# A change to a kernel

A Trainium2 kernel in raw Bass. Each change is traced through the code before it is run; then its result is given, and at the end why.

## The inputs

From the reference program:

~~~python
kernel_name = 'mk_xattn_ffn_d2_seqx_r8_52d185'
~~~

The reference program's inputs, by name, type and shape:

~~~text
x: float32 [4, 256, 256]
ctx_512: float32 [4, 256, 64]
mask_SxS2_bk1: bool [256, 256]
mask_BxS2_bf0: bool [4, 256]
L0_xattn_Wq: float32 [2048, 256]
L0_xattn_w_kc_q: float32 [16, 128, 192]
L0_xattn_w_kc_kv: float32 [16, 128, 64]
L0_xattn_W_qr: float32 [16, 192, 64]
L0_xattn_W_kr: float32 [16, 64, 64]
L0_xattn_Wo: float32 [256, 2048]
L0_ffn_w_fc: float32 [1024, 256]
L0_ffn_w_proj: float32 [256, 1024]
L1_xattn_Wq: float32 [64, 64]
L1_xattn_bq: float32 [64]
L1_xattn_Wk: float32 [64, 64]
L1_xattn_bk: float32 [64]
L1_ffn_w_router: float32 [256]
L1_ffn_b_router: float32 []
L1_ffn_norm1_w: float32 [256]
L1_ffn_wv: float32 [256, 256]
L1_ffn_bv: float32 [256]
L1_ffn_wo: float32 [256, 256]
L1_ffn_norm2_w: float32 [256]
L1_ffn_w_gate: float32 [256, 704]
L1_ffn_w_up: float32 [256, 704]
L1_ffn_w_down: float32 [704, 256]
~~~

## The kernel

This version passes the check below. Parts that the changes do not touch are left out, as marked.

~~~python
from contextlib import ExitStack
import concourse.bass as bass
from concourse import mybir
ALU = mybir.AluOpType
ACT = mybir.ActivationFunctionType
AX = mybir.AxisListType.X
F32 = mybir.dt.float32
F32R = mybir.dt.float32r
BF16 = mybir.dt.bfloat16
U16 = mybir.dt.uint16
U8 = mybir.dt.uint8
ABSMAX = bass.bass_isa.ReduceOp.absmax
P = 128
B, S, D = 4, 256, 256
TOK = B * S
NT = TOK // P
DK = D // P
H, K, DC, DCQ, R = 16, 128, 64, 192, 64
PAIRS = H // 2
RT = 2 * DCQ // P
CH = 512
FF0 = 4 * D
FT0 = FF0 // P
FF1 = 704
FT1 = -(-FF1 // P)
HK1 = 64
FP8_MAX = 448.0
MASKED = -1.5e38
NUNIT = 2 * B
SLOTS = 12
OUT_BANK = (0, 7, 2, 1)
AHEAD = 4
PREPS = 4
# ... lines 34 to 41 stand in the diff
GROUPS = 2 * PAIRS
STEP = SLOTS // 2
UNIT_AT = {0: 0, 1: 1, 3: 2, 4: 3}
TURN_AFTER = 3
CONTEXT_AT = 17
LAST = STEP * (GROUPS - 1) + CONTEXT_AT + 3
LAST_PAIR = SLOTS * PAIRS
PREP_AT = (1, 5, 7, 11)
SCALE_AT = LAST_PAIR - SLOTS + 3
CAST_AT = LAST_PAIR - 1
def unit_at(s):
    n, k = s // STEP - 2, UNIT_AT.get(s % STEP)
    return 4 * n + k if k is not None and 0 <= n < GROUPS else None
def batch_at(s):
    n, late = divmod(s - CONTEXT_AT, STEP // 2)
    return n if late == 0 and 0 <= n < B * PAIRS else None
def last_pair_at(s):
    n, late = divmod(s - LAST_PAIR - 7, STEP // 2)
    return n if late == 0 and 0 <= n < B else None
HALF = DCQ // 2
Q_BANK = (0, 1, 3, 4, 5, 6)
PIECE = 512
W8_PIECES = 2 * DK * FF0 // PIECE
C_WQ = 0
C_KCQ = C_WQ + 2 * D
C_KCKV = C_KCQ + 2 * DCQ
C_WO = C_KCKV + 2 * DC
C_QR = C_WO + 2 * D
C_KR = C_QR + 2 * DCQ
# ... lines 71 to 81 left out
def build(nc, x, ctx_t, ctx_n, blob, const_a, const_b, wq1_t, wk1_t, attn_mask, key_mask,
          w_fc_t, w_proj_t, small, w_router, wv_t, wo, w_gate, w_up, w_down, out):
    with ExitStack() as ctx:
        def sb(name, shape, dt=F32):
            return ctx.enter_context(nc.sbuf_tensor(name, shape, dt))
        def sem(name):
            return ctx.enter_context(nc.semaphore(name))
# ... lines 89 to 151 left out
        wgu_high = sb("wgu_high", [P, DK, 2 * FF1], F32R)
        wgu_rest = sb("wgu_rest", [P, DK, 2 * FF1], F32R)
        tail_all = sb("tail_all", [P, 2 * 2 * RT * CH])
        qk1 = sb("qk1", [P, NT, S])
        mbias = sb("mbias", [P, NT, S])
        wd = sb("wd", [P, FT1, D])
        wr = sb("wr", [P, D])
        with ExitStack() as attention_only:
# ... lines 160 to 166 left out
            mA = early("mA", [P, 2, S], U8)
            mK = early("mK", [P, B, S], U8)
            wqk1 = early("wqk1", [HK1, 2, HK1])
        weights_only.close()
        wd_high = sb("wd_high", [P, FT1, D], F32R)
        wd_rest = sb("wd_rest", [P, FT1, D], F32R)
        gated_hi = sb("gated_hi", [P, FT1, CH], F32R)
        gated_lo = sb("gated_lo", [P, FT1, CH], F32R)
# ... lines 175 to 190 left out
        wg = blobs[:, 0:DK * FF1].rearrange("p (a b) -> p a b", a=DK)
        wu = blobs[:, DK * FF1:2 * DK * FF1].rearrange("p (a b) -> p a b", a=DK)
# ... lines 193 to 195 left out
        bank = [ctx.enter_context(nc.psum_tensor(f"bank{i}", [P, 512], F32)) for i in range(8)]
# ... lines 197 to 200 left out
        d_x, d_ca, d_cb, d_ctx, d_small, d_mask = (sem(n) for n in
                                                    ("d_x", "d_ca", "d_cb", "d_ctx", "d_small", "d_mask"))
# ... lines 203 to 211 left out
        norm_ready, gate_done = sem("norm_ready"), sem("gate_done")
        turned = sem("turned")
        turned_copied = sem("turned_copied")
        qk_ready, qk_copied = sem("qk_ready"), sem("qk_copied")
        kv_turned, kv_ready, kva_ready = (sem(n) for n in ("kv_turned", "kv_ready", "kva_ready"))
        prep_ready, w1_high, w1_parts = sem("prep_ready"), sem("w1_high"), sem("w1_parts")
        wqk_ready = sem("wqk_ready")
        wkvo_ready = sem("wkvo_ready")
        turned_high = sem("turned_high")
        rot_ready, joined = sem("rot_ready"), sem("joined")
        ctx1_here, q_ready = sem("ctx1_here"), sem("q_ready")
        u_ready, u_copied = sem("u_ready"), sem("u_copied")
        scores_ready, max_ready, probs_ready = sem("scores_ready"), sem("max_ready"), sem("probs_ready")
        probsT_ready, probsT_copied = sem("probsT_ready"), sem("probsT_copied")
        sum_turned, normed, pv_ready, cT_copied = sem("sum_turned"), sem("normed"), sem("pv_ready"), sem("cT_copied")
        attn_ready, x1_ready = sem("attn_ready"), sem("x1_ready")
        wmax_ready, wmax_turned, wdiag_ready = sem("wmax_ready"), sem("wmax_turned"), sem("wdiag_ready")
        wmax_here, wscale_ready, wcast_ready, w8_ready = (sem(n) for n in
                                                         ("wmax_here", "wscale_ready", "wcast_ready", "w8_ready"))
        pad_ready, turned_max, cast_ready = sem("pad_ready"), sem("turned_max"), sem("cast_ready")
        everywhere = sem("everywhere")
        inv_ready, v_ready, x8_ready = sem("inv_ready"), sem("v_ready"), sem("x8_ready")
        m_ready = sem("m_ready")
        x8T_ready, x8T_copied = sem("x8T_ready"), sem("x8T_copied")
        z_ready, z_copied = sem("z_ready"), sem("z_copied")
        hscale_ready = sem("hscale_ready")
        square_ready, h8_ready = sem("square_ready"), sem("h8_ready")
        z2_ready, step_ready = sem("z2_ready"), sem("step_ready")
        mlp_ready, x2_ready = sem("mlp_ready"), sem("x2_ready")
# ... lines 241 to 247 stand in the diff
        h2_ready = sem("h2_ready")
        gate_ready, silu_ready, act_ready = sem("gate_ready"), sem("silu_ready"), sem("act_ready")
        down_ready, y_ready, base_ready = sem("down_ready"), sem("y_ready"), sem("base_ready")
        base_added, shifted_ready = sem("base_added"), sem("shifted_ready")
        v_first, shift3_ready = sem("v_first"), sem("shift3_ready")
        gated_high, gated_low = sem("gated_high"), sem("gated_low")
        wd_rounded, wd_low, down_taken = sem("wd_rounded"), sem("wd_low"), sem("down_taken")
        ident = ca[:, A_ID:A_ID + P]
        cosq = cb[:, B_CQ:B_CQ + RT * S].rearrange("p (r s) -> p r s", r=RT)
        sinq = cb[:, B_SQ:B_SQ + RT * S].rearrange("p (r s) -> p r s", r=RT)
        def w_view(f, start, n, parts=2):
            return wb[f % NBLOB][:, start:start + parts * n].rearrange("p (h n) -> p h n", h=parts)
        def w1_parts_of(w, i, folded):
            heads = folded[:, 0:2 * DCQ].rearrange("p (h u n) -> p h u n", h=2, u=2)
            shared = w[:, i, 2 * P:3 * P].rearrange("p (u h n) -> p h u n", u=2, h=2)
            return ((w[:, i, 0:2 * P].rearrange("p (h u n) -> p h u n", h=2, u=2), heads[:, :, :, 0:DC]),
                    (shared, heads[:, :, :, DC:HALF]))
        def w8_piece(j):
            half, lo = j // (W8_PIECES // 2), j % (W8_PIECES // 2) * PIECE
            dst = (wfc8, wpr8)[half][:].rearrange("p a b -> p (a b)")
            return half, (wst, wst2)[half][:, lo:lo + PIECE], dst[:, lo:lo + PIECE], \
                bf_m[:].rearrange("p a t -> p (a t)")[:, j % 4 * PIECE:(j % 4 + 1) * PIECE]
        def q_bank(m):
            return bank[Q_BANK[m]] if m < QSTEPS else pq
        def rots(n):
            return rot_low[n % 2][:], rot_up[:], rot_z[n % 2][:]
        def hbuf(t):
            return h_rows[:, t, :]
        def atbuf(t):
            return at_rows[:, t, :]
        def res_bank(t):
            return bank[t]
        def vo_bank(i):
            return (bank[1][:, 0:D], bank[3][:, 0:D], bank[1][:, D:2 * D])[i]
        def silu(n):
            return tails[0][:, n % 2, 0, :]
        def gatedT(ft):
            return [tails[0][:, 0, 1, :], tails[0][:, 0, 2, :], tails[0][:, 1, 1, :], tails[0][:, 1, 2, :],
                    tails[1][:, 0, 0, :], tails[1][:, 0, 1, :]][ft][0:rows_of(ft), :]
        def rows_of(ft):
            return min(P, FF1 - ft * P)
        def gate_bank(n):
            return bank[2 * GATE_PAIR[n]]
        def up_bank(n):
            return bank[2 * GATE_PAIR[n] + (n % FT1 < FT1 - 1)]
        def down_bank(t):
            return bank[DOWN_BANK[t]]
# ... lines 295 to 301 stand in the diff
            x_v = x.rearrange("(t p) d -> p t d", p=P)
            sp.dma_start(xs[:, 0:4, :], x_v[:, 0:4, :]).then_inc(d_x, 16)
            sp.dma_start(xs[:, 4:8, :], x_v[:, 4:8, :]).then_inc(d_x2, 16)
            sp.dma_start(ident, const_a[:, 0:A_CN]).then_inc(d_id, 16)
            sp.dma_start(wb[0][:, 0:C_KCKV], blob[0][:, 0:C_KCKV]).then_inc(d_first, 16)
            sp.dma_start(cb[:], const_b).then_inc(d_cb, 16)
            sp.dma_start(wb[0][:, C_KCKV:BLOB], blob[0][:, C_KCKV:BLOB]).then_inc(d_blob[0], 16)
            sp.dma_start(ca[:, A_CN:CA], const_a[:, A_CN:CA]).then_inc(d_ca, 16)
            sp.dma_start(ctxn, ctx_n.rearrange("(t p) d -> p t d", p=P)).then_inc(d_ctx, 16)
            sp.dma_start(wb[1], blob[1]).then_inc(d_blob[1], 16)
            sp.dma_start(sm[:], small).then_inc(d_small, 16)
            sp.wait_ge(turned, 4)
            sp.dma_start(wst.rearrange("p (k f) -> p k f", k=DK),
                         w_fc_t.rearrange("(k p) f -> p k f", p=P)).then_inc(d_fc, 16)
            sp.wait_ge(kv_ready, 1)
            sp.dma_start(wst2.rearrange("p (k f) -> p k f", k=FT0),
                         w_proj_t.rearrange("(k p) f -> p k f", p=P)).then_inc(d_pr, 16)
            for f in range(NBLOB, PAIRS):
                sp.wait_ge(prep_ready, PREPS * (f - NBLOB + 1))
                sp.dma_start(wb[f % NBLOB], blob[f]).then_inc(d_blob[f % NBLOB], 16)
            sp.wait_ge(prep_ready, PREPS * PAIRS)
            sp.dma_start(wg, w_gate.rearrange("(k p) f -> p k f", p=P)).then_inc(d_gate, 16)
            sp.dma_start(wu, w_up.rearrange("(k p) f -> p k f", p=P)).then_inc(d_gate, 16)
            sp.wait_ge(scores_ready, NUNIT * PAIRS)
            sp.dma_start(ctx1[:], ctx_t).then_inc(ctx1_here, 16)
            sp.dma_start(wqk1[:, 0, :], wq1_t).then_inc(d_wqk1, 16)
            sp.dma_start(wqk1[:, 1, :], wk1_t).then_inc(d_wqk1, 16)
            sp.dma_start(mA[:], attn_mask.rearrange("(a p) s -> p a s", p=P)).then_inc(d_mask, 16)
            sp.dma_start(mK[:].rearrange("p b s -> p (b s)"),
                         key_mask.rearrange("(o b) s -> o (b s)", o=1).to_broadcast([P, TOK])).then_inc(d_mask, 16)
# ... lines 332 to 334 left out
            full = FF1 // P
            sp.dma_start(wd[:, 0:full, :],
                         w_down[0:full * P, :].rearrange("(k p) f -> p k f", p=P)).then_inc(d_ffn1, 16)
            sp.dma_start(wd[0:FF1 - full * P, full, :], w_down[full * P:FF1, :]).then_inc(d_ffn1, 16)
# ... lines 339 to 344 left out
        def _(pool):
            steps = [0]
            def in_order(ins):
                steps[0] += 1
                ins.then_inc(pool_step, 1)
                pool.wait_ge(pool_step, steps[0])
# ... lines 351 to 373 left out
            kt = bf_m[:].rearrange("p a t -> p (a t)").bitcast(F32)[:, 0:NT * DC].rearrange("p (b a d) -> p b a d", b=B, a=2)
            cx = ctxn.rearrange("p (b a) d -> p b a d", b=B)
            kv_rows = kva[:]
            ka = kv_rows.rearrange("p (b a) d -> p b a d", b=B)
# ... lines 378 to 380 left out
            for a in range(2):
                pool.tensor_tensor(ka[:, :, a, :], cx[:, :, a, :], cosn[:, a, :].unsqueeze(1).to_broadcast([P, B, DC]),
                                   ALU.mult)
                for lo, other in ((0, hd), (hd, 0)):
                    ins = pool.tensor_tensor(kt[:, :, a, lo:lo + hd], cx[:, :, a, other:other + hd],
                                             sinn[:, a, lo:lo + hd].unsqueeze(1).to_broadcast([P, B, hd]), ALU.mult)
            in_order(ins)
            pool.tensor_tensor(kv_rows, kv_rows, kt.rearrange("p b a d -> p (b a) d"), ALU.add).then_inc(kva_ready, 1)
            join(0, 0)
            join(0, 1)
            join(0, 2)
            join(1, 0)
            join(1, 1)
            join(1, 2)
            for s in range(SLOTS, LAST + 1):
                m = s // 2
                if unit_at(s - 1) is not None:
                    norm_probs(unit_at(s - 1))
                if s % 2 == 1 and m < ALLQ:
                    join(m // RT, m % RT)
            pool.wait_ge(d_small, 16)
            pool.wait_ge(rot_ready, ALLQ)
            for k in range(DK):
                in_order(pool.memset(bvb[:, k, :], 1.0))
                ins = pool.tensor_scalar(bvb[:, k, :], bvb[:, k, :], sm[:, M_BV + k:M_BV + k + 1], None, ALU.mult)
            ins.then_inc(bvb_ready, 1)
            pool.wait_ge(d_mask, 32)
            in_order(pool.tensor_scalar(ktmp[:].rearrange("p (b s) -> p b s", b=B), mK[:], MASKED, None,
                                        ALU.mult))
# ... lines 410 to 428 stand in the diff
                    .then_inc(wgu_low, 1)
            def powers(n, gr, a, o):
                lo, hi = gr * NT // 2, (gr + 1) * NT // 2
                power(n, a[:, lo:hi], minus_half[:, lo:hi], o[:, lo:hi])
            def shifted_tiles(gr):
                pool.wait_ge(vo_copied, 3)
                pool.wait_ge(square_ready, NT)
                for t in range(gr * NT // 2, (gr + 1) * NT // 2):
                    pool.wait_ge(norm_ready, NT + t + 1)
                    pool.tensor_tensor(atbuf(t), xn[:, t, :], bvo, ALU.add).then_inc(shifted_ready, 1)
            powers(4, 0, c_ve, c_y)
            powers(5, 0, c_ve, c_y)
            powers(6, 0, c_q, c_y1)
            shifted_tiles(0)
            powers(7, 0, c_ve, c_y)
            powers(8, 1, c_ve, c_y)
            powers(9, 1, c_ve, c_y)
            powers(10, 1, c_q, c_y1)
            shifted_tiles(1)
            powers(11, 1, c_ve, c_y)
            pool.wait_ge(norm_ready, 2 * NT)
            pool.wait_ge(h2_ready, NT)
            for gr in range(2):
                lo, hi = gr * NT // 2, (gr + 1) * NT // 2
                pool.tensor_tensor(qk1[:, lo:hi, :], xs[:, lo:hi, :], xn[:, lo:hi, :], ALU.add).then_inc(base_ready, 1)
        @block.scalar
        def _(act):
            def turned_copy(first, dst, done, parts):
                for n, i in enumerate(parts):
# ... lines 458 to 474 left out
            for t in range(4, NT):
                act.activation(xn[:, t, :], xs[:, t, :], ACT.Identity, bias=negmean[:, t:t + 1],
                               scale=rstd[:, t:t + 1]).then_inc(norm_ready, 1)
# ... lines 478 to 493 left out
            for s in range(SLOTS, LAST + 1):
# ... lines 495 to 519 left out
                if slot - 1 in (PREP_AT[0], PREP_AT[2]) and f + 1 < PAIRS:
                    fold_copy(f + 1, PREP_AT.index(slot - 1))
                n = batch_at(s)
                if n is not None:
                    g, b = n // B, n % B
                    act.wait_ge(pv_ready, n + 1)
                    act.copy(cT[:, g, b * S:(b + 1) * S], pV[b % 2][:, 0:S]).then_inc(cT_copied, 1)
                if 0 <= s - CAST_AT < W8_PIECES:
                    j = s - CAST_AT
                    half, src, _, step = w8_piece(j)
                    act.wait_ge(wscale_ready, 1)
                    if j >= 4:
                        act.wait_ge(w8_ready, j - 3)
                    act.activation(step, src, ACT.Abs, scale=wsi20[:, half:half + 1])
                    act.activation(src, src, ACT.Copy, scale=wsi[:, half:half + 1]).then_inc(wcast_ready, 1)
            def step_size(t):
                if t:
                    act.wait_ge(v_ready, t)
                else:
                    act.wait_ge(v_first, 1)
                act.activation(steps_x[:, t, :], xn[:, t, :], ACT.Abs, scale=2.0 ** 20).then_inc(m_ready, 1)
            def round_gate(i):
                act.wait_ge(d_gate, 32)
                w, cols = wgu_parts[i]
                act.copy(wgu_high[:, :, cols], w).then_inc(wgu_rounded, 1)
            def qk_copy(b):
                act.wait_ge(qk_ready, 4 + b + 1)
                act.activation(qk1[:, 2 * b:2 * b + 2, :].rearrange("p a s -> p (a s)"), bank[QK_BANK[b]][:], ACT.Copy,
                               scale=float(HK1) ** -0.5).then_inc(qk_copied, 1)
            def x8T_copies(c):
                act.wait_ge(x8T_ready, c + 1)
                for k in range(DK):
                    act.copy(x8T[:, k, c * CH:(c + 1) * CH],
                             bank[4 + 2 * c + k][:].bitcast(BF16)[:, 0:CH]).then_inc(x8T_copied, 1)
            def z_square(n):
                c, ft = n // FT0, n % FT0
# ... lines 556 to 561 stand in the diff
                    n = 2 * i + c
                    act.wait_ge(qk_ready, n + 1)
                    act.activation(proj1[:, i, c * CH:(c + 1) * CH], bank[4 + n][0:HK1, :], ACT.Identity,
                                   bias=sm[0:HK1, M_BQ + i:M_BQ + i + 1]).then_inc(qk_copied, 1)
            for k in range(DK):
                act.wait_ge(vo_ready, k + 1)
                act.activation(wvo[:, k, :], vo_bank(k), ACT.Copy,
                               scale=sm[:, M_N1 + k:M_N1 + k + 1]).then_inc(vo_copied, 1)
            act.wait_ge(vo_ready, 3)
            act.copy(bvo, vo_bank(2)).then_inc(vo_copied, 1)
            step_size(0)
            step_size(1)
            step_size(2)
            step_size(3)
            step_size(4)
            step_size(5)
            round_gate(0)
            round_gate(1)
            x8T_copies(0)
            step_size(6)
            step_size(7)
            round_gate(2)
            round_gate(3)
            x8T_copies(1)
            for n in range(2 * FT0):
                z_square(n)
            act.wait_ge(hscale_ready, 1)
            act.wait_ge(w8_ready, W8_PIECES)
            act.wait_ge(mbias_ready, 1)
            act.wait_ge(z2_ready, 2 * FT0)
            for t in range(NT):
# ... lines 593 to 599 left out
                ins = act.activation(m, r, ACT.Copy, scale=sc[:, 1:2])
# ... lines 601 to 604 left out
                act.activation(v, r, ACT.Copy, scale=sc[:, 0:1]).then_inc(square_ready, 1)
# ... lines 606 to 614 left out
            for p, k in wd_parts:
                act.copy(wd_high[p, k, :], wd[p, k, :]).then_inc(wd_rounded, 1)
            softmax(0)
            def norm_rows(c):
                act.wait_ge(shift3_ready, c + 1)
                for t in range(4 * c, 4 * c + 4):
                    act.activation(xn[:, t, :], xs[:, t, :], ACT.Identity, bias=negmean[:, t:t + 1],
                                   scale=rstd[:, t:t + 1]).then_inc(norm_ready, 1)
            def tail_copy(c):
                for k in range(DK):
                    act.wait_ge(turned, 6 + 4 * c + k + 1)
                    act.activation(tail_hi[:, k, :], bank[4 + 2 * c + k][:], ACT.Copy,
                                   scale=sm[:, M_N2 + k:M_N2 + k + 1]).then_inc(tail_high, 1)
            norm_rows(0)
            turned_copy(4, tailT, turned_copied, (0, 1))
            def h_squares(c):
                for t in range(4 * c, 4 * c + 4):
                    act.wait_ge(h_ready, t + 1)
                    act.activation(mbias[:, t, :], hbuf(t), ACT.Square, accum_out=ssq[:, t:t + 1]).then_inc(ssq_ready, 1)
# ... lines 634 to 636 left out
            def silus(n):
                m = rows_of(n % FT1)
                act.wait_ge(gate_ready, n + 1)
                if n >= 2:
                    act.wait_ge(act_ready, n - 1)
                act.activation(silu(n)[P - m:P, :], gate_bank(n)[0:m, :], ACT.Silu).then_inc(silu_ready, 1)
            def high_part(n):
                c, ft = n // FT1, n % FT1
                act.wait_ge(act_ready, n + 1)
                if c:
                    act.wait_ge(down_ready, 4)
                act.copy(gated_hi[0:rows_of(ft), ft, :], gatedT(ft)).then_inc(gated_high, 1)
# ... lines 649 to 677 left out
        def _(dve):
            steps = [0]
            def in_order(ins):
                steps[0] += 1
                ins.then_inc(dve_step, 1)
                dve.wait_ge(dve_step, steps[0])
# ... lines 684 to 696 left out
            def normalise(t):
                return dve.tensor_scalar(xn[:, t, :], xs[:, t, :], mv[:, t, 0:1], rstd[:, t:t + 1],
                                         ALU.subtract, ALU.mult)
            def w1_low(f, i):
                dve.wait_ge(w1_high, 2 * f + i + 1)
                for (to, src), (high, _) in zip(w1_parts_of(w1[f % 2][1], i, fold_bank(f, i)),
                                                w1_parts_of(w1[f % 2][0], i, fold_bank(f, i))):
                    ins = dve.tensor_tensor(to, src, high.bitcast(F32), ALU.subtract)
                ins.then_inc(w1_parts, 1)
            def turned_low(i):
                dst = (i % 2, slice((i // 2) * CH, (i // 2 + 1) * CH))
                dve.wait_ge(turned_high, i + 1)
                dve.tensor_tensor(xnT[1][:, dst[0], dst[1]], bank[4 + i][:], xnT[0][:, dst[0], dst[1]].bitcast(F32),
                                  ALU.subtract).then_inc(turned_copied, 1)
# ... lines 711 to 770 left out
            for s in range(SLOTS, LAST + 1):
# ... lines 772 to 807 left out
                if 0 <= s - CAST_AT - 1 < W8_PIECES:
# ... lines 809 to 811 left out
                    in_order(dve.scalar_tensor_tensor(out=src, in0=step, scalar=1.5 * 2.0 ** 14, in1=src,
                                                      op0=ALU.max, op1=ALU.subtract))
                    dve.scalar_tensor_tensor(out=dst, in0=step, scalar=1.5 * 2.0 ** 14, in1=src,
                                             op0=ALU.max, op1=ALU.subtract).then_inc(w8_ready, 1)
# ... lines 816 to 818 left out
            in_order(x1_tiles(B - 2))
            for t in range(NT - 2):
                dve.bn_aggr(mv[:, t, :], stats[:, t, :])
            dve.wait_ge(attn_ready, B)
            dve.tensor_tensor(xs[:, NT - 2:NT, :].rearrange("p t d -> p (t d)"), bank[OUT_BANK[B - 1]][:],
                              xs[:, NT - 2:NT, :].rearrange("p t d -> p (t d)"), ALU.add).then_inc(x1_ready, 1)
            dve.wait_ge(x1_ready, B)
# ... lines 826 to 837 left out
            dve.tensor_tensor(spread[:, 0, :], spread[:, 0, :], mean, ALU.subtract)
            in_order(dve.tensor_tensor(spread[:, 1, :], mean, spread[:, 1, :], ALU.subtract))
# ... lines 840 to 856 left out
            for t in range(NT):
                dve.wait_ge(m_ready, t + 1)
                in_order(dve.scalar_tensor_tensor(out=xn[:, t, :], in0=steps_x[:, t, :], scalar=1.5 * 2.0 ** 14,
                                                  in1=xn[:, t, :], op0=ALU.max, op1=ALU.subtract))
                dve.scalar_tensor_tensor(out=x8[:, t, :], in0=steps_x[:, t, :], scalar=1.5 * 2.0 ** 14, in1=xn[:, t, :],
                                         op0=ALU.max, op1=ALU.subtract).then_inc(x8_ready, 1)
            for n in range(2 * FT0):
                c, ft = n // FT0, n % FT0
                dve.wait_ge(z_ready, n + 1)
                dve.tensor_scalar(relu[:, ft, c * CH:(c + 1) * CH], bank[n % 4][:], 0.0, 0.0, ALU.max, ALU.max,
# ... lines 867 to 895 left out
            def gate_scores(gr):
                for t in range(*groups[gr]):
                    dve.scalar_tensor_tensor(out=xn[:, t, :], in0=xs[:, t, :], scalar=mv[:, t, 0:1], in1=qk1[:, t, :],
                                             op0=ALU.subtract, op1=ALU.mult).then_inc(gate_done, 1)
            def mask_scores(gr):
# ... lines 901 to 903 left out
                for t in range(lo, hi):
                    ins = dve.scalar_tensor_tensor(out=xn[:, t, :], in0=xn[:, t, :], scalar=rstd[:, t:t + 1],
                                                   in1=mbias[:, t, :], op0=ALU.mult, op1=ALU.add)
# ... lines 907 to 915 left out
                    dve.scalar_tensor_tensor(out=xs[:, t, :], in0=xn[:, t, :], scalar=c_r[:, t:t + 1],
                                             in1=xs[:, t, :], op0=ALU.mult, op1=ALU.add).then_inc(x3_ready, 1)
            def x3_statistics(gr):
                lo, hi = groups[gr]
                for t in range(lo, hi):
                    dve.wait_ge(x3_ready, t + 1)
                    ins = dve.bn_stats(stats[:, t, :], xs[:, t, :])
                in_order(ins)
                aggregate(5 + 4 * gr, lo, hi)
                in_order(dve.reciprocal(c_q[:, lo:hi], c_ve[:, lo:hi]))
                in_order(dve.tensor_tensor(c_q[:, lo:hi], c_q[:, lo:hi], mv[:, lo:hi, 1], ALU.mult))
                dve.tensor_scalar(c_q[:, lo:hi], c_q[:, lo:hi], 1e-6, None, ALU.add).then_inc(variance_ready, 1)
            def norm_tiles(gr):
                lo, hi = groups[gr]
                newton(5 + 4 * gr, rstd, lo, hi)
                for t in range(lo, hi):
                    normalise(t).then_inc(norm_ready, 1)
            def h_tile(t):
                dve.wait_ge(res_ready, t + 1)
                dve.wait_ge(shifted_ready, t + 1)
                dve.scalar_tensor_tensor(out=hbuf(t), in0=res_bank(t)[:, 0:D], scalar=r1[:, t:t + 1],
                                         in1=atbuf(t), op0=ALU.mult, op1=ALU.add).then_inc(h_ready, 1)
            def h_square(gr):
                lo, hi = groups[gr]
                dve.wait_ge(ssq_ready, hi)
                dve.tensor_scalar(c_ve[:, lo:hi], ssq[:, lo:hi], 1.0 / D, 1e-6, ALU.mult,
                                  ALU.add).then_inc(variance_ready, 1)
            def h2_tiles(gr):
                lo, hi = groups[gr]
# ... lines 945 to 950 stand in the diff
                                         op0=ALU.max, op1=ALU.subtract).then_inc(step_ready, 1)
            def h8_second(t):
                dve.wait_ge(step_ready, t + 1)
                dve.scalar_tensor_tensor(out=h8[:, :, t * P:(t + 1) * P],
                                         in0=hm[t % 3].rearrange("p (f s) -> p f s", f=FT0), scalar=1.5 * 2.0 ** 14,
                                         in1=hv[t % 3].rearrange("p (f s) -> p f s", f=FT0),
                                         op0=ALU.max, op1=ALU.subtract).then_inc(h8_ready, 1)
            def h8_tile(t):
                h8_first(t)
                h8_second(t)
            dve.wait_ge(z2_ready, 2 * FT0)
            dve.wait_ge(mbias_ready, 1)
            in_order(dve.tensor_scalar(hv[0].rearrange("p (f s) -> p f s", f=FT0), relu[:, :, 0:P], sc[:, 0:1], None,
                                       ALU.mult))
            for t in range(3):
                h8_tile(t)
            x2_tile(0)
            h8_tile(3)
            x2_tile(1)
            h8_tile(4)
            x2_tile(2)
            in_order(x2_tile(3))
            aggregate(4, 0, half)
            dve.wait_ge(mbias_ready, 1)
            dve.wait_ge(qk_copied, 6)
            gate_scores(0)
            mask_scores(0)
            largest(0)
            h8_tile(5)
            x3_sums(0)
            x3_statistics(0)
            x2_tile(4)
            newton(5, rstd, 0, half)
            dve.scalar_tensor_tensor(out=negmean[:, 0:half], in0=mv[:, 0:half, 0], scalar=-1.0, in1=rstd[:, 0:half],
                                     op0=ALU.mult, op1=ALU.mult).then_inc(shift3_ready, 1)
            h8_tile(6)
            x2_tile(5)
            dve.wait_ge(variance_ready, 6)
            newton(6, r1, 0, half, of=(c_q, c_y1))
            h_tile(0)
            h8_first(7)
            for t in range(1, half):
                h_tile(t)
# ... lines 994 to 999 stand in the diff
            def tail_lows(c):
                for k in range(DK):
                    dve.wait_ge(tail_high, 2 * c + k + 1)
                    dve.scalar_tensor_tensor(out=tail_lo[:, k, :], in0=bank[4 + 2 * c + k][:],
                                             scalar=sm[:, M_N2 + k:M_N2 + k + 1], in1=tail_hi[:, k, :].bitcast(F32),
# ... lines 1005 to 1019 stand in the diff
                m = rows_of(ft)
                dve.wait_ge(silu_ready, n + 1)
                dve.tensor_tensor(gatedT(ft), up_bank(n)[P - m:P, :], silu(n)[P - m:P, :],
                                  ALU.mult).then_inc(act_ready, 1)
            def low_part(n):
                c, ft = n // FT1, n % FT1
                m = rows_of(ft)
                dve.wait_ge(gated_high, n + 1)
                dve.tensor_tensor(gated_lo[0:m, ft, :], gatedT(ft), gated_hi[0:m, ft, :].bitcast(F32),
                                  ALU.subtract).then_inc(gated_low, 1)
            def add_base(t):
                dve.tensor_tensor(hbuf(t), hbuf(t), xs[:, t, :], ALU.add).then_inc(base_added, 1)
            def routes():
                dve.wait_ge(d_router, 16)
                for t in range(NT):
                    ins = dve.scalar_tensor_tensor(out=wst2[:, t * D:(t + 1) * D], in0=xn[:, t, :], scalar=1.0,
                                                   in1=wr[:], op0=ALU.mult, op1=ALU.mult,
                                                   accum_out=score[:, t:t + 1])
                in_order(ins)
                in_order(dve.tensor_scalar(routed[:], score[:], sm[:, M_BR:M_BR + 1], 0.0, ALU.add, ALU.is_gt))
            def take(t):
                dve.wait_ge(down_ready, t + 1)
                dve.wait_ge(base_added, t + 1)
                dve.tensor_tensor(hbuf(t), down_bank(t)[:, 0:D], hbuf(t), ALU.add).then_inc(down_taken, 1)
            def choose(t):
                dve.wait_ge(down_taken, t + 1)
                dve.wait_ge(base_ready, t // half + 1)
                dve.copy_predicated(qk1[:, t, :], routed[:, t:t + 1].to_broadcast([P, D]), hbuf(t))\
                    .then_inc(y_ready, 1)
            gated(0)
            x3_statistics(1)
            gated(1)
            newton(9, rstd, half, NT)
            dve.scalar_tensor_tensor(out=negmean[:, half:NT], in0=mv[:, half:NT, 0], scalar=-1.0, in1=rstd[:, half:NT],
                                     op0=ALU.mult, op1=ALU.mult).then_inc(shift3_ready, 1)
            dve.wait_ge(variance_ready, 10)
            newton(10, r1, half, NT, of=(c_q, c_y1))
            gated(2)
            gated(3)
            low_part(0)
            low_part(1)
# ... lines 1061 to 1066 stand in the diff
            h_square(1)
            low_part(4)
            low_part(5)
            dve.wait_ge(variance_ready, 11)
            newton(11, r2, half, NT)
            h2_tiles(1)
            for t in range(half):
                add_base(t)
            tail_lows(1)
            for t in range(half):
                take(t)
            routes()
            gated(6)
            choose(0)
            choose(1)
            gated(7)
            low_part(6)
            choose(2)
            choose(3)
            gated(8)
            low_part(7)
            for t in range(half, NT):
                add_base(t)
            gated(9)
            low_part(8)
            gated(10)
            low_part(9)
            low_part(10)
            gated(11)
# ... lines 1096 to 1100 left out
        def _(pe):
# ... lines 1102 to 1207 left out
            def context(n):
                b = n % B
# ... lines 1210 to 1220 left out
            def project_ahead(n):
                t, f = n // (PAIRS - 1), n % (PAIRS - 1)
                if f == 0:
                    pe.wait_ge(cT_copied, B * (PAIRS - 1) + t // 2 + 1 - B)
# ... lines 1225 to 1234 left out
            def project_last(i):
                pe.wait_ge(cT_copied, B * (PAIRS - 1) + i + 1)
# ... lines 1237 to 1261 left out
            for s in range(SLOTS, LAST + 1):
# ... lines 1263 to 1273 left out
                if slot in PREP_AT and f + 1 < PAIRS:
                    prep(f + 1, PREP_AT.index(slot))
# ... lines 1276 to 1298 left out
            project_last(B - 1)
            pe.wait_ge(x1_ready, B)
# ... lines 1301 to 1323 left out
            def expand(n):
                c, ft = n // FT0, n % FT0
                if ft == 0:
# ... lines 1327 to 1329 left out
                for k in range(DK):
                    ins = pe.matmul(bank[n % 4][:], wfc8[:, k, ft * P:(ft + 1) * P],
# ... lines 1332 to 1349 left out
            pe.wait_ge(bvb_ready, 1)
# ... lines 1351 to 1373 left out
            for b in range(1, B):
# ... lines 1375 to 1377 left out
            def contract(t):
                pe.wait_ge(h8_ready, t + 1)
                if t >= 2:
                    pe.wait_ge(x2_ready, t - 1)
                for ft in range(FT0):
                    ins = pe.matmul(bank[6 + t % 2][:, 0:D], h8[:, ft, t * P:(t + 1) * P], wpr8[:, ft, :],
                                    start=(ft == 0), stop=(ft == FT0 - 1))
                ins.then_inc(mlp_ready, 1)
            def turn_norm(c):
                turn(1, lambda t: xn[:, t, :], norm_ready, NT, (2 * c, 2 * c + 1))
            def attend(c):
                pe.wait_ge(turned_copied, 6 + 2 * c)
                for t in range(4 * c, 4 * c + 4):
                    for k in range(DK):
                        ins = pe.matmul(res_bank(t)[:, 0:D], tailT[:, k, t * P:(t + 1) * P], wvo[:, k, :],
                                        start=(k == 0), stop=(k == DK - 1))
                    ins.then_inc(res_ready, 1)
            contract(0)
            for t in range(1, 5):
                keep_busy(6, 3)
                contract(t)
            keep_busy(28, 3)
            contract(5)
            keep_busy(24, 3)
            pe.wait_ge(qk_copied, 8)
            turn_norm(0)
            contract(6)
            attend(0)
            contract(7)
# ... lines 1407 to 1430 stand in the diff
                ins.then_inc(gate_ready, 1)
            def down(t, fts):
# ... lines 1433 to 1438 stand in the diff
                return ins
            def down_two(t):
                down(t, range(FT1 - 1))
                down(t + 1, range(FT1 - 1))
# ... lines 1443 to 1463 stand in the diff
def tables(np):
    def sincos(dim):
        expo = np.arange(0, dim, 2, dtype=np.float32) / np.float32(dim)
        inv = (1 / (10000.0 ** expo.astype(np.float64)).astype(np.float32)).astype(np.float32)
        f = np.repeat(np.arange(S, dtype=np.float32)[:, None] * inv[None, :], 2, axis=1).astype(np.float64)
        return np.sin(f).astype(np.float32), np.cos(f).astype(np.float32)
    sin_q, cos_q = sincos(DCQ)
    own, rest = np.arange(DC), np.tile(np.arange(DC, HALF), 2)
    cos_t, sin_t = cos_q.T, sin_q.T
    cos_rows = [np.concatenate([cos_t[i], cos_t[i + HALF]]) for i in (own, own, rest)]
    sin_rows = [np.concatenate([sin_t[i + HALF], -sin_t[i]]) for i in (own, own, rest)]
    const_b = np.concatenate(cos_rows + sin_rows, axis=1)
    sin_k, cos_k = sincos(DC)
    sign = np.where(np.arange(DC) < DC // 2, np.float32(-1), np.float32(1))
    sin_k = sin_k * sign
    row = lambda a: a.reshape(2, P, DC).transpose(1, 0, 2).reshape(P, 2 * DC)
    const_a = np.concatenate([np.eye(P, dtype=np.float32), row(cos_k), row(sin_k)], axis=1)
    return np.ascontiguousarray(const_a), np.ascontiguousarray(const_b)
def kernel(x, ctx_512, mask_SxS2_bk1, mask_BxS2_bf0, L0_xattn_Wq, L0_xattn_w_kc_q, L0_xattn_w_kc_kv,
           L0_xattn_W_qr, L0_xattn_W_kr, L0_xattn_Wo, L0_ffn_w_fc, L0_ffn_w_proj, L1_xattn_Wq, L1_xattn_bq,
           L1_xattn_Wk, L1_xattn_bk, L1_ffn_w_router, L1_ffn_b_router, L1_ffn_norm1_w, L1_ffn_wv, L1_ffn_bv,
           L1_ffn_wo, L1_ffn_norm2_w, L1_ffn_w_gate, L1_ffn_w_up, L1_ffn_w_down):
    import numpy as np
    import concourse.bacc as bacc
    from concourse.bass_utils import run_bass_kernel_spmd
    a = np.asarray
    by_col = a(ctx_512).reshape(TOK, DC).T
    def paired(w):
        return w.reshape(PAIRS, 2, w.shape[1], w.shape[2]).transpose(0, 2, 1, 3).reshape(PAIRS, w.shape[1], -1)
# ... lines 1493 to 1527 left out
    return r.results[0]["out"].reshape(B, S, D)
~~~

## The check

Each version is built for the chip and then run in the instruction-level simulator with its race detector on. The run must end, and the outputs must be finite and agree with the reference within bounds. A version can fail by a data race, a semaphore race, a deadlock, NaN or inf, wrong values, a read of memory that it has not written, or a refusal by the build. The simulator fills memory that was never written with NaN and refuses most reads of bytes that still belong to an earlier tile.

## Change 1, to the kernel above

~~~diff
--- before.py
+++ after.py
@@ -34,8 +34,9 @@
 WARM = 24
 PROBS = 3
 QK_BANK = (0, 2, 4, 5)
-GATE_PAIR = (0, 1, 2, 0, 1, 0, 1, 0, 1, 0, 1, 0)
-GATED_FIRST = (0, 0, 0, 1, 2, 4, 5, 6, 7, 8, 9, 10)
+GATE_PAIR = (0, 1, 2, 3, 0, 1, 1, 0, 1, 0, 1, 0)
+GATED_FIRST = (0, 0, 0, 0, 1, 2, 6, 5, 7, 8, 9, 10)
+WD_CUT = (3, FT1 - 1, FT1)
 DOWN_BANK = (4, 5, 0, 1, 4, 5, 6, 7)
 QSTEPS = 2 * RT
 ALLQ = PAIRS * QSTEPS
@@ -241,7 +242,7 @@
         mbias_ready = sem("mbias_ready")
         gated_ready, soft_ready, x3_ready = sem("gated_ready"), sem("soft_ready"), sem("x3_ready")
         vo_ready, vo_copied = sem("vo_ready"), sem("vo_copied")
-        bvb_ready, d_gate = sem("bvb_ready"), sem("d_gate")
+        bvb_ready, d_gate, mask_scaled = sem("bvb_ready"), sem("d_gate"), sem("mask_scaled")
         wgu_rounded, wgu_low = sem("wgu_rounded"), sem("wgu_low")
         tail_high, tail_low = sem("tail_high"), sem("tail_low")
         res_ready, h_ready, ssq_ready = sem("res_ready"), sem("h_ready"), sem("ssq_ready")
@@ -295,7 +296,8 @@
         full = (FT1 - 1) * P
         wgu_parts = [(w[:, :, lo:hi], slice(to, to + hi - lo)) for w, tos in ((wg, (0, 2 * full)), (wu, (full, full + FF1)))
                      for (lo, hi), to in zip(((0, full), (full, FF1)), tos)]
-        wd_parts = ((slice(0, P), slice(0, FF1 // P)), (slice(0, FF1 % P), slice(FF1 // P, FT1)))
+        wd_parts = ((slice(0, P), slice(0, WD_CUT[0])), (slice(0, P), slice(WD_CUT[0], WD_CUT[1])),
+                    (slice(0, FF1 % P), slice(WD_CUT[1], FT1)))
         block = ctx.enter_context(nc.Block())
         @block.sync
         def _(sp):
@@ -410,19 +412,22 @@
             def mask_rows(b):
                 mb = mbias[:, 2 * b:2 * b + 2, :]
                 kb = ktmp[:, b * S:(b + 1) * S].unsqueeze(1).to_broadcast([P, 2, S])
-                in_order(pool.tensor_scalar(mb, mA[:], MASKED, None, ALU.mult))
+                if b < 2:
+                    in_order(pool.tensor_scalar(mb, mA[:], MASKED, None, ALU.mult))
+                else:
+                    pool.wait_ge(mask_scaled, b - 1)
                 return pool.tensor_tensor(mb, mb, kb, ALU.add)
             for b in range(2):
                 mask_rows(b)
             power(3, c_ve[:], minus_half[:], c_y[:])
+            for b in range(2, B):
+                ins = mask_rows(b)
+            ins.then_inc(mbias_ready, 1)
             pool.wait_ge(inv_ready, 1)
             for t in range(1, NT):
                 pool.tensor_scalar(xn[:, t, :], xs[:, t, :], negmean[:, t:t + 1], xscale[:, t:t + 1],
                                    ALU.add, ALU.mult).then_inc(v_ready, 1)
             pool.wait_ge(x8_ready, NT)
-            for b in range(2, B):
-                ins = mask_rows(b)
-            ins.then_inc(mbias_ready, 1)
             for i, (w, cols) in enumerate(wgu_parts):
                 pool.wait_ge(wgu_rounded, i + 1)
                 pool.tensor_tensor(wgu_rest[:, :, cols], w, wgu_high[:, :, cols].bitcast(F32), ALU.subtract)\
@@ -556,6 +561,9 @@
                 act.wait_ge(z_copied, n + 1)
                 r = relu[:, ft, c * CH:(c + 1) * CH]
                 act.activation(r, r, ACT.Square).then_inc(z2_ready, 1)
+            act.wait_ge(d_mask, 32)
+            for b in range(2, B):
+                act.activation(mbias[:, 2 * b:2 * b + 2, :], mA[:], ACT.Copy, scale=MASKED).then_inc(mask_scaled, 1)
             act.wait_ge(d_small, 16)
             for i in range(2):
                 for c in range(2):
@@ -945,6 +953,11 @@
                 dve.wait_ge(h_ready, hi)
                 for t in range(lo, hi):
                     dve.tensor_scalar(atbuf(t), hbuf(t), r2[:, t:t + 1], None, ALU.mult).then_inc(h2_ready, 1)
+            def wd_part(i):
+                p, k = wd_parts[i]
+                dve.wait_ge(wd_rounded, i + 1)
+                dve.tensor_tensor(wd_rest[p, k, :], wd[p, k, :], wd_high[p, k, :].bitcast(F32),
+                                  ALU.subtract).then_inc(wd_low, 1)
             def h8_first(t):
                 dve.wait_ge(square_ready, t + 1)
                 dve.scalar_tensor_tensor(out=hv[t % 3], in0=hm[t % 3], scalar=1.5 * 2.0 ** 14, in1=hv[t % 3],
@@ -994,6 +1007,7 @@
             h8_second(7)
             x2_tile(6)
             h_square(0)
+            wd_part(0)
             dve.wait_ge(variance_ready, 7)
             newton(7, r2, 0, half)
             h2_tiles(0)
@@ -1005,15 +1019,12 @@
                                              op0=ALU.mult, op1=ALU.subtract).then_inc(tail_low, 1)
             in_order(x2_tile(7))
             aggregate(8, half, NT)
-            tail_lows(0)
             dve.wait_ge(qk_copied, 8)
             gate_scores(1)
             mask_scores(1)
             largest(1)
-            dve.wait_ge(wd_rounded, 2)
-            for p, k in wd_parts:
-                dve.tensor_tensor(wd_rest[p, k, :], wd[p, k, :], wd_high[p, k, :].bitcast(F32),
-                                  ALU.subtract).then_inc(wd_low, 1)
+            tail_lows(0)
+            wd_part(1)
             x3_sums(1)
             def gated(n):
                 c, ft = n // FT1, n % FT1
@@ -1061,6 +1072,7 @@
             gated(4)
             low_part(2)
             low_part(3)
+            wd_part(2)
             gated(5)
             for t in range(half, NT):
                 h_tile(t)
@@ -1407,24 +1419,26 @@
             pe.wait_ge(wgu_low, 4)
             keep_busy(8, 4)
             turn(2, atbuf, h2_ready, 0, (0, 1))
-            def gate_up(n):
-                c, ft = n // FT1, n % FT1
-                m = rows_of(ft)
+            def gate_outs(n):
+                ft = n % FT1
+                if ft == FT1 - 1:
+                    return ((gate_bank(n)[:], slice(2 * full, 2 * full + P)),)
+                return ((gate_bank(n)[:], slice(ft * P, (ft + 1) * P)),
+                        (up_bank(n)[:], slice(full + ft * P, full + (ft + 1) * P)))
+            def gate_high(n):
+                c = n // FT1
                 if GATED_FIRST[n]:
                     pe.wait_ge(act_ready, GATED_FIRST[n])
                 if n == 7:
                     pe.wait_ge(down_taken, 4)
-                if m == P:
-                    outs = ((gate_bank(n)[:], slice(ft * P, (ft + 1) * P)),
-                            (up_bank(n)[:], slice(full + ft * P, full + (ft + 1) * P)))
-                else:
-                    outs = ((gate_bank(n)[:], slice(2 * full, 2 * full + P)),)
-                for o, cols in outs:
+                for o, cols in gate_outs(n):
                     for k in range(DK):
                         pe.wait_ge(tail_high, 2 * c + k + 1)
                         pe.matmul(o, wgu_high[:, k, cols], tail_hi[:, k, :], start=(k == 0), stop=False)
                         pe.matmul(o, wgu_rest[:, k, cols], tail_hi[:, k, :], start=False, stop=False)
-                for o, cols in outs:
+            def gate_low(n):
+                c = n // FT1
+                for o, cols in gate_outs(n):
                     for k in range(DK):
                         pe.wait_ge(tail_low, 2 * c + k + 1)
                         ins = pe.matmul(o, wgu_high[:, k, cols], tail_lo[:, k, :], start=False, stop=(k == DK - 1))
@@ -1433,6 +1447,7 @@
                 for ft in fts:
                     m = rows_of(ft)
                     pe.wait_ge(gated_low, FT1 * (t // 4) + ft + 1)
+                    pe.wait_ge(wd_low, [ft < cut for cut in WD_CUT].index(True) + 1)
                     ins = product(down_bank(t)[:, 0:D], (gated_hi[0:m, ft, (t % 4) * P:(t % 4 + 1) * P],
                                                          gated_lo[0:m, ft, (t % 4) * P:(t % 4 + 1) * P]),
                                   (wd_high[0:m, ft, :], wd_rest[0:m, ft, :]), ft == 0, ft == FT1 - 1)
@@ -1443,21 +1458,25 @@
                 for i in range(2):
                     down(t + i, (FT1 - 1,)).then_inc(down_ready, 1)
             pe.wait_ge(h_ready, 4)
-            for n in range(5):
-                gate_up(n)
             pe.wait_ge(x2_ready, NT)
+            for n in range(4):
+                gate_high(n)
+            for n in range(4):
+                gate_low(n)
+            for n in (4, 5):
+                gate_high(n)
+                gate_low(n)
+            pe.wait_ge(act_ready, 4)
             turn_norm(1)
-            gate_up(5)
-            pe.wait_ge(act_ready, 3)
             attend(1)
-            pe.wait_ge(wd_low, 2)
             pe.wait_ge(h_ready, 6)
             down_two(0)
             turn(2, atbuf, h2_ready, 0, (2, 3))
             for t in (2, 3):
                 down(t, range(FT1)).then_inc(down_ready, 1)
             for n in range(6, 2 * FT1):
-                gate_up(n)
+                gate_high(n)
+                gate_low(n)
             down_two(4)
             for t in (6, 7):
                 down(t, range(FT1)).then_inc(down_ready, 1)
~~~

### Trace

1. The diff, in order.
- Constants: `GATE_PAIR` becomes (0,1,2,3,0,1,1,0,1,0,1,0), `GATED_FIRST` becomes (0,0,0,0,1,2,6,5,7,8,9,10), and `WD_CUT` = (3,5,6) is new.
- A semaphore `mask_scaled` is new, and `wd_parts` grows from two to three pieces.
- Pool: `mask_rows(2)` and `mask_rows(3)` move before the `inv_ready` wait. For b >= 2 the multiply is replaced by a wait on `mask_scaled`.
- ACT: two scaled copies mA -> mbias rows 4..7 are added.
- DVE: `wd_part(i)` is added. `tail_lows(0)` moves behind `largest(1)`. `wd_part(0)`, `(1)`, `(2)` are placed separately.
- PE: `gate_up` splits into `gate_high` and `gate_low`, and `down` waits on `wd_low` per ft. The order becomes four highs, four lows, then n = 4 and 5, then `turn_norm(1)`, `attend(1)` and the down products.

2. Mask chain. Can Pool's `pool.wait_ge(mask_scaled, b - 1)` be part of a cycle? It waits for 1, then 2, before producing any `v_ready`. ACT's `step_size(1)` needs `v_ready` 1. The ACT copies stand after the `def z_square` body and before `act.wait_ge(d_small, 16)`, so ahead of every `step_size`. They wait only for `d_mask` 32, which Pool has already passed. No cycle shows in the printed lines. Pool's add reads rows 4..5 after increment 1 and rows 6..7 after increment 2. The operands are a U8 SBUF source and an F32 SBUF output on ScalarE, with an immediate scale, which are legal. What formerly lay under mbias rows 4..7 depends on omitted allocations.

3. wd pieces. `wd_parts` covers k 0..2, k 3..4, and rows 0..63 of k 5 (704 mod 128 = 64). ACT's loop gives `wd_rounded` 1, 2, 3, and `wd_part(i)` waits for i+1. In `down`, `[ft < cut for cut in WD_CUT].index(True) + 1` gives 1 for ft 0, 1, 2, then 2 for ft 3, 4, and 3 for ft 5. That matches the DVE order of `wd_low` increments.

4. Bank table for the first gates: n=0 has banks 0/1, n=1 has 2/3, n=2 has 4/5, n=3 has 6/7. Banks 0..3 held `res_bank(0..3)`, and `pe.wait_ge(h_ready, 4)` releases them. Banks 6/7 held the `contract` outputs read by `x2_tile`, and `pe.wait_ge(x2_ready, NT)` now stands before the loop, so n=3 is covered.

5. Who still needs banks 4/5 when n=2 begins? PE fills them with `turn(2, atbuf, h2_ready, 0, (0, 1))`. Two engines read them:
- ACT, `act.activation(tail_hi[:, k, :], bank[4 + 2 * c + k][:], ...)`, which increments `tail_high`.
- DVE, `dve.scalar_tensor_tensor(out=tail_lo[:, k, :], in0=bank[4 + 2 * c + k][:], ...)`, which increments `tail_low`.
With c=0 these are bank 4 for k=0 and bank 5 for k=1.

6. PE by hand, new order. `gate_high(0)` waits for `tail_high` 1 and 2 and writes banks 0, 1. `gate_high(1)` has the same waits and writes banks 2, 3. `gate_high(2)`: `GATED_FIRST[2]` is 0, so there is no `act_ready` wait. The n == 7 wait does not apply. `tail_high` 1 and 2 are already met. It then runs `pe.matmul(o, ..., start=(k == 0), ...)` with o = bank[4], then bank[5]. No `tail_low` wait has been executed yet, because the first is in `gate_low(0)`, after `gate_high(3)`.
In the old order the second half of `gate_up(0)` waited for `tail_low` 1 and 2 before `gate_up(2)`; that wait protected banks 4/5.

7. Does some other wait imply that DVE has finished `tail_lows(0)`? The nearest candidate is `x2_ready` 8. Its last producer is `in_order(x2_tile(7))`, and after that DVE runs `aggregate(8, half, NT)`, `gate_scores(1)`, `mask_scores(1)`, `largest(1)`, and only then `tail_lows(0)`. So `x2_ready` 8 comes before the reads. `h_ready` 4 is earlier still. `tail_high` is incremented by ACT, whose `tail_copy` waits only for `turned` in its printed body and reads the same bank without waiting for `tail_low`. `wgu_low` 4 comes from Pool and is unrelated. None of these is ordered after the DVE reads.

8. Size of the window: after `x2_ready` 8 PE needs only eight matmuls per gate for n=0 and n=1 before it writes bank 4. DVE has the aggregation plus score, mask and maximum work over tiles 4..7 first. The overwrite is thus likely to precede the read, which would give `tail_lo` from gate partial sums. It may also coincide with it. The Trainium skill's PSUM page says that a TensorE write and a VectorE access to one bank and quadrant need a semaphore between them, and that the chip does not arbitrate. Either way the pair is unordered.

9. Remaining gates. n=4 (pair 0) waits for `act_ready` 1 and n=5 (pair 1) for 2, matching n=0 and n=1. `act_ready` 4 precedes `turn_norm(1)` and `attend(1)`, which use banks 4..7, so the readers of n=2 and n=3 are done. n=6 (pair 1) waits for 6 and n=7 (pair 0) for 5 plus `down_taken` 4. n=8 waits for 7, n=9 for 8, n=10 for 9 and n=11 for 10. These releases cover each prior user.

10. Deadlock check of the middle. DVE `gated(3)` needs `gate_ready` 4, which PE gives after `tail_low` 2, already issued by DVE. `gated(4)` and `gated(5)` need gates 4 and 5, needing `act_ready` 1 and 2. `h_tile(4)` onward needs `attend(1)`, which needs `act_ready` 4 and the turned copies. `wd_part(2)` precedes `gated(5)`, hence `wd_low` 3 does not depend on PE's down products. No cycle appears.

11. Weighing. The mask transfer and the `wd_low` split hold on the printed lines. The bank 4/5 conflict is on every schedule: `gate_high(2)` writes what `tail_lows(0)` reads, and only `tail_high` stands between them. Bad values would follow from the same fault, but the unordered access is met first. The forecast is a data race between the PE matmul into bank 4 and the DVE read of bank 4.

Verdict before the run: it fails with a data race (chance of passing: 3 in 100).

### Result

The version failed with a data race.

~~~text
PsumBankConflict: PSUM bank conflict (core 0): DVE READ(bank4) and the earlier PE WRITE(bank4) both use PSUM bank 4, partitions 0-31, and nothing orders them: the earlier instruction is PE instruction #1322 and engine DVE is only synchronized with PE instructions through #1298.
Prior Instruction I-4485 :  PE Matmult out=[dt.float32@bank4_set:[[512, 128], [1, 512]]] in=[dt.float32r@tail_hi_set+512:[[1024, 128], [1, 512]], dt.float32r@wgu_rest_set+1664:[[2816, 128], [1, 128]]] start_tensor_calc=False stop_tensor_calc=False tile_size=(128, 128) tile_position=(0, 0) 
Current Instruction I-2442 : DVE TensorScalarPtr wait:S[tail_high]>=1 out=[dt.float32r@tail_lo_set:[[1024, 128], [1, 512]]] in=[dt.float32@bank4_set:[[512, 128], [1, 512]], dt.float32@sm_set+2:[[9, 128], [1, 1]], dt.float32@tail_hi_set:[[1024, 128], [1, 512]]] op0=AluOpType.mult reverse0=False op1=AluOpType.subtract reverse1=False apply_transpose=False is_tensor_scalar_addr=False is_scalar_tensor_tensor=True is_tensor_tensor_scan=False negate_second_output=False  update:S[tail_low]++1
~~~

## Trying a fix

Steps 5 to 8 found it: PE #1322, `gate_high(2)`, writes bank4 ahead of the DVE read in `tail_lows(0)`; DVE knows PE only through #1298. PE needs `tail_low` 2 before that gate, covering banks 4 and 5. Gate 3 uses other banks and can go ahead.

~~~diff
--- before.py
+++ after.py
@@ -1460,6 +1460,8 @@
             pe.wait_ge(h_ready, 4)
             pe.wait_ge(x2_ready, NT)
-            for n in range(4):
+            for n in (0, 1, 3):
                 gate_high(n)
+            pe.wait_ge(tail_low, DK)
+            gate_high(2)
             for n in range(4):
                 gate_low(n)
~~~

`tail_low` 2 follows both DVE reads, so gate 2 can no longer overwrite banks 4 and 5 early. `tail_lows(0)` waits for no gate, and `gate_low(0)` already needed this count, so the wait adds no cycle. Gate 3 keeps its `x2_ready` guard on banks 6 and 7. The main risk is hidden: left-out ACT lines may order a copy of `turn_norm(1)` before `silus(3)`, which would deadlock at `act_ready` 4. A pass is more likely than not. Chance of passing: 73 in 100.

The patched version passed the check.

The run confirms that the wait orders both DVE reads before gate 2, and the deadlock that the forecast feared from left-out ACT lines did not occur; the patched version was not run on a chip. It cures the fault. Gate 2's first half gives up its place ahead of the reads, while gates 0, 1 and 3 keep theirs. The printed gates show no other such place.

## Why change 1 failed

The rule is that every read of a PSUM bank by another engine must be ordered, directly or through other waits, before a later PE write to the same bank and quadrant. It follows from the Trainium skill's PSUM page, and the check enforces it. `tail_high` speaks only for ACT's reads; `tail_low` speaks for DVE's. Before the change, the second half of `gate_up(0)` waited for `tail_low` 1 and 2, and so protected banks 4 and 5 from `gate_up(2)`.

A chip could meet the fault, depending on timing. DVE could compute `tail_lo` from gate partial sums, or the accesses could overlap, which that page says is not arbitrated and raises an error.

The trace in hindsight. Steps 5 to 7 decided it, and they hold: both readers of banks 4 and 5, the missing `tail_low` wait before `gate_high(2)`, and `x2_ready` 8 coming before `tail_lows(0)` on DVE. The message bears out step 8's guess that the write would come first.

Recounted: eight matmuls per `gate_high` call for n=0 and n=1, the bank pairs, the `WD_CUT` indices, and the `act_ready` values for gates 4 to 11 all agree with the code.

Step 2 left open what lay under mbias rows 4..7, since some of the allocations are left out. The patched version keeps the mask transfer and the three-way `wd_low` split, and its pass supports steps 2 and 3 in the simulator. It also keeps four highs ahead of four lows, with gate 2 last among the highs, so step 10's finding of no cycle is supported for that order. The trace named no second fault, and the run showed none.

To carry over. When a matmul group is split so that its first half is issued ahead for several outputs, list the waits in the postponed half and check whether any of them also freed a PSUM bank that a later first half writes, for every engine that reads that bank.
